# A change to a kernel

A Trainium2 kernel in Tile for eight cores. Each change is traced through the code before it is run; then its result is given, and at the end why.

## The inputs

From the reference program:

~~~python
kernel_name = 'mk_recurrent_d1_jaxref_r8_78caa7'
~~~

The reference program's inputs, by name, type and shape, before any split over the cores:

~~~text
L0_attn_hidden_states: bfloat16 [2, 1024, 512]
L0_attn_in_proj_w: bfloat16 [10304, 512]
L0_attn_conv_weight: bfloat16 [6144, 4]
L0_attn_conv_bias: bfloat16 [6144]
L0_attn_dt_bias: bfloat16 [64]
L0_attn_A_log: bfloat16 [64]
L0_attn_D: bfloat16 [64]
L0_attn_norm_weight: bfloat16 [4096]
L0_attn_out_proj_w: bfloat16 [512, 4096]
L0_ffn_lora_A: bfloat16 [8, 16, 512]
L0_ffn_lora_B: bfloat16 [8, 512, 16]
L0_ffn_W: bfloat16 [512, 512]
L0_ffn_bias: bfloat16 [512]
L0_ffn_lora_weights: bfloat16 [8]
~~~

## The kernel

This version passes the check below.

~~~python
from contextlib import ExitStack
import concourse.bass as bass
from concourse import mybir
from concourse.kernels.custom_comms.mesh import tile_mesh_einops_device
dt = mybir.dt
ALU = mybir.AluOpType
AF = mybir.ActivationFunctionType
BF = dt.bfloat16
F32 = dt.float32
ALL = ("core_a", "core_b", "hbm")
RG = [list(range(8))]
B, L, DM = 2, 1024, 512
NBLK, CPB, Q = 4, 4, 128
LOG_FLOOR = -87.0
NEG = -30000.0
def input_shard_spec():
    return {
        "L0_attn_dt_bias": (ALL,),
        "L0_attn_A_log": (ALL,),
        "L0_attn_D": (ALL,),
        "L0_attn_norm_weight": (ALL,),
        "L0_attn_out_proj_w": (None, ALL),
        "L0_ffn_lora_B": (None, ALL, None),
        "L0_ffn_W": (ALL, None),
        "L0_ffn_bias": (ALL,),
    }
def kernel(tc, ins, outs):
    nc = tc.nc
    V, S, G, T = nc.vector, nc.scalar, nc.gpsimd, nc.tensor
    X = ins["L0_attn_hidden_states"]
    W = ins["L0_attn_in_proj_w"]
    CW, CB_ = ins["L0_attn_conv_weight"], ins["L0_attn_conv_bias"]
    out = outs[0]
    pid = nc.partition_id()
    ET = mybir.EngineType
    with ExitStack() as es:
        cp = es.enter_context(tc.sbuf_pool(name="const", bufs=1))
        wp = es.enter_context(tc.sbuf_pool(name="work", bufs=2))
        kp = es.enter_context(tc.sbuf_pool(name="chunk", bufs=3))
        pmm = es.enter_context(tc.psum_pool(name="pmm", bufs=4))
        psm = es.enter_context(tc.psum_pool(name="psm", bufs=1))
        pa = es.enter_context(tc.psum_pool(name="pa", bufs=2))
        pto = es.enter_context(tc.psum_pool(name="pto", bufs=1))
        xs = [cp.tile([128, CPB, DM], BF, name=f"xs{n}") for n in range(NBLK)]
        xT = [cp.tile([128, CPB * 4, Q], BF, name=f"xT{n}") for n in range(NBLK)]
        wT = {nm: cp.tile([128, 4, r], BF, name=f"wT{nm}") for nm, r in (("c", 128), ("b", 128), ("x", 512), ("z", 512))}
        hb = cp.tile([128, 6, 2, 3 + L], BF, name="hb")
        Gt = cp.tile([128, 16, 128], BF, name="Gt")
        R = cp.tile([128, 8, CPB, 128], BF, name="R")
        ones = cp.tile([128, 128], BF, name="ones")
        mh = cp.tile([128, 4], F32, name="mh")
        eps = cp.tile([128, 1], F32, name="eps")
        sq = cp.tile([128, 512], BF, name="sq")
        w0 = cp.tile([128, 4], F32, name="w0")
        ident = cp.tile([128, 128], BF, name="ident")
        triu = cp.tile([128, 128], BF, name="triu")
        tril = cp.tile([128, 128], BF, name="tril")
        diag = cp.tile([128, 4, 3, 128], BF, name="diag")
        diagBC = cp.tile([128, 2, 4, 128], BF, name="diagBC")
        gm = cp.tile([128, 63], BF, name="gm")
        wdf = cp.tile([128, 4, 72], BF, name="wdf")
        Aneg = cp.tile([128, 8], F32, name="Aneg")
        woT = cp.tile([128, 4, DM], BF, name="woT")
        xcol = cp.tile([128, 16, 64], BF, name="xcol")
        Sst = [cp.tile([128, 512], BF, name=f"Sst{i}") for i in range(2)]
        blk = [dict() for _ in range(NBLK)]
        ck = [dict() for _ in range(16)]
        def load_x(n, c0, c1, eng):
            b, hf = divmod(n, 2)
            eng.dma_start(out=xs[n][:, c0:c1],
                          in_=X[b, hf * 512 + c0 * 128:hf * 512 + c1 * 128, :].rearrange("(c p) d -> p c d", p=128))
        def load_wT(nm, off, rows):
            nc.sync.dma_start_transpose(wT[nm][:], W[bass.ds(pid * rows + off, rows), :])
        def small(name, shape, src, eng):
            t = cp.tile(shape, BF, name=name)
            eng.dma_start(out=t[:], in_=src)
            return t
        bc128 = lambda k, w: ins[k][:].unsqueeze(0).broadcast_to([128, w])
        def pool_diag():
            for bk in range(4):
                G.tensor_tensor(out=diag[:, bk], in0=ident[:].unsqueeze(1).broadcast_to([128, 3, 128]),
                                in1=cwx[:, bk, 1:4].unsqueeze(2).broadcast_to([128, 3, 128]), op=ALU.mult)
            for i, w in enumerate((cwB, cwC)):
                G.tensor_tensor(out=diagBC[:, i], in0=ident[:].unsqueeze(1).broadcast_to([128, 4, 128]),
                                in1=w[:].unsqueeze(2).broadcast_to([128, 4, 128]), op=ALU.mult)
        def pool_mask():
            G.affine_select(out=gm[:], in_=ones[:, 0:63], compare_op=ALU.is_ge, fill=0.0, base=-2,
                            pattern=[[-2, 63]], channel_multiplier=1)
            for cmp, fill, base, pat, cm in (
                    (ALU.is_ge, 0.0, 0, [[0, 8], [1, 128]], -2),
                    (ALU.is_ge, 0.0, 1, [[0, 8], [-1, 128]], 2),
                    (ALU.not_equal, 1.0, -64, [[-1, 8], [0, 128]], 1),
                    (ALU.not_equal, 1.0, -72, [[-1, 8], [0, 128]], 1)):
                G.affine_select(out=R[:, :, 0, :], in_=R[:, :, 0, :], compare_op=cmp, fill=fill, base=base, pattern=pat, channel_multiplier=cm)
        prep = {}
        def prep_small_weights():
            prep["lbT"] = lbT = cp.tile([128, 64], BF, name="lbT")
            pl = psm.tile([128, 512], BF, name="psm")
            T.transpose(pl[:, 0:64], lbs[:].rearrange("o n r -> o (n r)"), ident[0:64, 0:64])
            S.activation(out=lbT[:], in_=pl[:, 0:64], func=AF.Copy, scale=2.0)
        def prep_wdf():
            lbT = prep["lbT"]
            pw = pmm.tile([128, 512], F32, name="pmm")
            pwv = pw[:, 0:288].rearrange("p (k o) -> p k o", k=4)
            for k in range(4):
                ks = slice(k * 128, (k + 1) * 128)
                T.matmul(pwv[:, k, 8:72], lhsT=wf_n[:, ks], rhs=ident[0:64, 0:64], start=True, stop=False)
                T.matmul(pwv[:, k, 8:72], lhsT=la_n[:, ks], rhs=lbT[:], start=False, stop=True)
                T.matmul(pwv[:, k, 0:8], lhsT=wdt_n[:, ks], rhs=ident[0:8, 0:8], start=True, stop=True)
            S.copy(out=wdf[:], in_=pwv)
        def ln_stats(n, cs, mid=None):
            w = len(cs)
            st = wp.tile([128, w, 6], F32, name=f"st{w}")
            mv = wp.tile([128, w, 2], F32, name=f"mv{w}")
            rs = wp.tile([128, w], F32, name=f"rs{w}")
            for i, c in enumerate(cs):
                V.bn_stats(out=st[:, i], in_=xs[n][:, c])
                if mid and i in mid:
                    mid[i]()
            for i, c in enumerate(cs):
                V.bn_aggr(out=mv[:, i], in_=st[:, i])
            if n < 2:
                S.activation(out=rs[:], in_=mv[:, :, 1], func=AF.Ln, bias=eps[:])
                S.activation(out=rs[:], in_=rs[:], func=AF.Exp, scale=-0.5)
            else:
                V.tensor_scalar(out=rs[:], in0=mv[:, :, 1], scalar1=1e-5, scalar2=None, op0=ALU.add)
                G.tensor_tensor(out=rs[:], in0=rs[:], in1=mh[:, 0:w], op=ALU.pow)
            return n, cs, mv, rs
        def ln_norm(n, cs, mv, rs, only):
            for i, c in enumerate(cs):
                if i in only:
                    V.tensor_scalar(out=xs[n][:, c], in0=xs[n][:, c], scalar1=mv[:, i, 0:1], scalar2=rs[:, i:i + 1],
                                    op0=ALU.subtract, op1=ALU.mult)
        def ln_apply(n, cs, mv, rs, split=False):
            if split:
                for h in ((0, 1), (2, 3)):
                    ln_norm(n, cs, mv, rs, h)
                    nc.sync.dma_start_transpose(xT[n][:, h[0] * 4:h[0] * 4 + 8],
                                                xs[n][:, h[0]:h[0] + 2].rearrange("p c d -> p (c d)"))
                return
            ln_norm(n, cs, mv, rs, range(4))
            c0, c1 = cs[0], cs[-1] + 1
            nc.sync.dma_start_transpose(xT[n][:, c0 * 4:c1 * 4], xs[n][:, c0:c1].rearrange("p c d -> p (c d)"))
        def xTk(n, k):
            return xT[n][:].rearrange("p (c k) t -> p c k t", k=4)[:, :, k, :]
        def dtffn(n, later=False):
            d = blk[n]
            if n == 3:
                d["v"] = None
            else:
                d["v"] = cp.tile([128, 8 if n == 2 else CPB, 8], F32, name=f"dtv{n}")
            vt = blk[min(n, 2)]["v"]
            v0 = CPB if n == 3 else 0
            d["fpre"] = cp.tile([128, CPB, 64], F32, name=f"fpre{n}")
            p = psm.tile([128, 512], F32, name="psm")
            pv = p[:, 0:288].rearrange("p (c o) -> p c o", c=CPB)
            for c in range(CPB):
                for k in range(4):
                    T.matmul(pv[:, c, :], lhsT=xT[n][:, c * 4 + k, :], rhs=wdf[:, k, :], start=(k == 0), stop=(k == 3))
            V.tensor_tensor(out=vt[:, v0:v0 + CPB], in0=pv[:, :, 0:8],
                            in1=dtb[:].unsqueeze(1).broadcast_to([128, CPB, 8]), op=ALU.add)
            def fpre():
                V.tensor_tensor(out=d["fpre"][:], in0=pv[:, :, 8:72],
                                in1=fb[:].unsqueeze(1).broadcast_to([128, CPB, 64]), op=ALU.add)
            if later:
                return fpre
            fpre()
        def nle():
            S.preload_act_table_set("natural_log_exp_and_others")
        nch = lambda n: 8 if n == 2 else CPB
        def D_neg(n):
            d = blk[n]
            d["na"] = na = cp.tile([128, nch(n), 8], F32, name=f"dtna{n}")
            V.scalar_tensor_tensor(out=na[:], in0=d["v"][:], scalar=-1.0, in1=d["v"][:], op0=ALU.mult, op1=ALU.min)
        def D_sp(n):
            na = blk[n]["na"]
            S.activation(out=na[:], in_=na[:], func=AF.Exp)
            S.activation(out=na[:], in_=na[:], func=AF.Ln, bias=1.0)
        def D_chain(n, mid=()):
            d = blk[n]
            w = nch(n)
            mk = lambda nm, t=F32: cp.tile([128, w, 8], t, name=f"{nm}{n}")
            v, na = d["v"], d["na"]
            for f in mid:
                f()
            d["dt"] = dtp = mk("dtp")
            V.scalar_tensor_tensor(out=dtp[:], in0=v[:], scalar=0.0, in1=na[:], op0=ALU.max, op1=ALU.add)
            da = mk("da")
            V.scalar_tensor_tensor(out=da[:], in0=dtp[:], scalar=-1.0, in1=Aneg[:].unsqueeze(1).broadcast_to([128, w, 8]),
                                   op0=ALU.mult, op1=ALU.mult)
            V.tensor_scalar(out=da[:], in0=da[:], scalar1=LOG_FLOOR, scalar2=None, op0=ALU.max)
            d["dah"] = dah = cp.tile([128, 2, w, 8], BF, name=f"dah{n}")
            V.tensor_copy(out=dah[:, 0], in_=da[:])
            V.tensor_tensor(out=dah[:, 1], in0=da[:], in1=dah[:, 0], op=ALU.subtract)
            d["ldt"] = ldt = mk("ldt")
            V.tensor_scalar(out=ldt[:], in0=dtp[:], scalar1=1e-18, scalar2=None, op0=ALU.max)
        def D_ldt(n):
            S.activation(out=blk[n]["ldt"][:], in_=blk[n]["ldt"][:], func=AF.Ln)
        def D_cums(n, later=False):
            d = blk[n]
            p = psm.tile([128, 512], F32, name="psm")
            dah = d["dah"]
            w = nch(n)
            W8 = w * 8
            for i, m in enumerate((triu, tril, ones)):
                for j in range(2):
                    T.matmul(p[:, i * W8:(i + 1) * W8], lhsT=m[:], rhs=dah[:, j].rearrange("p c h -> p (c h)"),
                             start=(j == 0), stop=(j == 1))
            cv = p[:, 0:W8].rearrange("p (c h) -> p c h", c=w)
            gs = Gt[:, n * CPB:n * CPB + w]
            q = d["ldt"]
            V.scalar_tensor_tensor(out=q[:], in0=cv, scalar=-1.0, in1=q[:], op0=ALU.mult, op1=ALU.add)
            V.tensor_scalar(out=gs[:, :, 96:104], in0=cv, scalar1=-1.0, scalar2=None, op0=ALU.mult)
            V.scalar_tensor_tensor(out=gs[:, :, 104:112], in0=cv, scalar=-1.0, in1=gs[:, :, 96:104],
                                   op0=ALU.mult, op1=ALU.subtract)
            V.tensor_copy(out=gs[:, :, 64:72], in_=q[:])
            V.tensor_tensor(out=gs[:, :, 72:80], in0=q[:], in1=gs[:, :, 64:72], op=ALU.subtract)
            ewd = cp.tile([128, 3, w, 8], F32, name=f"ewd{n}")
            S.activation(out=ewd[:].rearrange("p a c h -> p (a c h)"), in_=p[:, 0:3 * W8], func=AF.Exp)
            wdt = cp.tile([128, w, 8], BF, name=f"wdt{n}")
            dec = cp.tile([128, w, 8], BF, name=f"dec{n}")
            def post():
                V.tensor_tensor(out=wdt[:], in0=ewd[:, 1], in1=d["dt"][:], op=ALU.mult)
                V.tensor_copy(out=dec[:], in_=ewd[:, 2])
            for m in ((2, 3) if n == 2 else (n,)):
                c0 = (m - n) * CPB
                blk[m]["ewd"] = ewd[:, :, c0:c0 + CPB]
                blk[m]["wdt"] = wdt[:, c0:c0 + CPB]
                blk[m]["dec"] = dec[:, c0:c0 + CPB]
            if later:
                return post
            post()
        def segT(n):
            d = blk[n]
            p = psm.tile([128, CPB, 128], BF, name="psm")
            for c in range(CPB):
                T.transpose(p[:, c, :], Gt[:, n * CPB + c, :], ident[:])
            d["ls"] = ls = wp.tile([128, CPB, 128], BF, name="ls")
            V.tensor_copy(out=ls[:], in_=p[:])
            for i in range(2):
                nc.sync.dma_start(out=R[80 + i:81 + i], in_=ls[96 + 8 * i:104 + 8 * i])
            d["Lm"] = wp.tile([128, CPB, 8, 128], BF, name="Lm")
        def seg(n, q):
            d = blk[n]
            c, i = divmod(q, 2)
            p = pmm.tile([128, 512], F32, name="pmm")
            T.matmul(p[:].rearrange("p (h t) -> p h t", h=4), lhsT=d["ls"][0:82, c, :], rhs=R[0:82, i * 4:(i + 1) * 4, c, :],
                     start=True, stop=True)
            S.activation(out=d["Lm"][:, c, i * 4:(i + 1) * 4, :].rearrange("p h t -> p (h t)"), in_=p[:], func=AF.Exp)
        def inproj(n, i, eng=None):
            b, base = n // 2, (n % 2) * 512
            nm, col = ("x", i) if i < 4 else (("b", 0) if i == 4 else ("c", 0))
            p = pmm.tile([128, 512], F32, name="pmm")
            for k in range(4):
                T.matmul(p[:].rearrange("p (c t) -> p c t", c=CPB), lhsT=wT[nm][:, k, col * 128:(col + 1) * 128],
                         rhs=xTk(n, k), start=(k == 0), stop=(k == 3))
            o = hb[:, i, b, 3 + base:3 + base + 512]
            if eng is V:
                V.tensor_copy(out=o, in_=p[:])
            else:
                S.copy(out=o, in_=p[:])
        def tap0(n, bk):
            b, base = n // 2, (n % 2) * 512
            if "h0" not in blk[n]:
                blk[n]["h0"] = wp.tile([128, 4, 512], BF, name="h0")
            if n == 1 or n and bk < 2:
                S.activation(out=blk[n]["h0"][:, bk], in_=hb[:, bk, b, base:base + 512], func=AF.Identity,
                             scale=w0[:, bk:bk + 1], bias=cbx[:, bk:bk + 1])
            else:
                V.tensor_scalar(out=blk[n]["h0"][:, bk], in0=hb[:, bk, b, base:base + 512], scalar1=cwx[:, bk, 0:1],
                                scalar2=cbx[:, bk:bk + 1], op0=ALU.mult, op1=ALU.add)
        def convbc(n, i, ks=range(4)):
            b, base = n // 2, (n % 2) * 512
            w, bias = (cwB, cbB) if i == 4 else (cwC, cbC)
            if 0 in ks:
                blk[n][f"cv{i}"] = wp.tile([128, 512], F32, name=f"cacc{i}")
            a = blk[n][f"cv{i}"]
            for k in ks:
                src = hb[:, i, b, base + k:base + k + 512]
                if k == 0:
                    V.tensor_scalar(out=a[:], in0=src, scalar1=w[:, 0:1], scalar2=bias[:], op0=ALU.mult, op1=ALU.add)
                else:
                    V.scalar_tensor_tensor(out=a[:], in0=src, scalar=w[:, k:k + 1], in1=a[:], op0=ALU.mult, op1=ALU.add)
        def silubc(n):
            d = blk[n]
            b, base = n // 2, (n % 2) * 512
            for i, nm in ((5, "Cch"), (4, "Bch")):
                d[nm] = t = wp.tile([128, CPB, 128], BF, name=nm)
                tf = t[:].rearrange("p c t -> p (c t)")
                if n < 2:
                    p = pmm.tile([128, 512], F32, name="pmm")
                    for k in range(4):
                        T.matmul(p[:], lhsT=diagBC[:, i - 4, k, :], rhs=hb[:, i, b, base + k:base + k + 512],
                                 start=(k == 0), stop=(k == 3))
                    S.activation(out=tf, in_=p[:], func=AF.Silu, bias=(cbB if i == 4 else cbC)[:])
                else:
                    S.activation(out=tf, in_=d[f"cv{i}"][:], func=AF.Silu)
        def silug(n):
            d = blk[n]
            d["g"] = g = cp.tile([128, CPB, 64], BF, name=f"g{n}")
            S.activation(out=g[:], in_=d["fpre"][:], func=AF.Silu)
        def btok(n):
            d = blk[n]
            p = psm.tile([128, CPB, 128], BF, name="psm")
            for c in range(CPB):
                T.transpose(p[:, c, :], d["Bch"][:, c, :], ident[:])
            d["Btok"] = t = wp.tile([128, CPB, 128], BF, name="Btok")
            V.tensor_copy(out=t[:], in_=p[:])
        ph = lambda ap: ap.rearrange("s (p h) -> s p h", h=8)
        bc = lambda ap: ap.unsqueeze(1).broadcast_to([128, 64, 8])
        def convx(i):
            n, c = divmod(i, CPB)
            b, base = n // 2, (n % 2) * 512
            p = pmm.tile([128, 512], F32, name="pmm")
            pv = p[:].rearrange("s (b q) -> s b q", b=4)
            o = base + c * 128
            for bk in range(4):
                for k in range(4):
                    lt = blk[n]["h0"][:, bk, c * 128:(c + 1) * 128] if k == 0 else hb[:, bk, b, o + k:o + k + 128]
                    T.matmul(pv[:, bk, :], lhsT=lt, rhs=ident[:] if k == 0 else diag[:, bk, k - 1, :],
                             start=(k == 0), stop=(k == 3))
            ck[i]["x"] = x = kp.tile([128, 512], BF, name="xc")
            S.activation(out=x[:].rearrange("s (p h) -> s h p", h=8), in_=p[:].rearrange("s (h p) -> s h p", h=8), func=AF.Silu)
        def zproj(i):
            n, c = divmod(i, CPB)
            p = pmm.tile([128, 512], F32, name="pmm")
            for k in range(4):
                T.matmul(p[:], lhsT=xT[n][:, c * 4 + k, :], rhs=wT["z"][:, k, :], start=(k == 0), stop=(k == 3))
            ck[i]["sz"] = sz = kp.tile([128, 512], BF, name="sz")
            S.activation(out=sz[:], in_=p[:], func=AF.Silu)
        def xD(i):
            e = ck[i]
            e["xD"] = y = kp.tile([128, 512], BF, name="xD")
            G.tensor_tensor(out=ph(y[:]), in0=ph(e["x"][:]), in1=bc(Db[:]), op=ALU.mult)
        def xw(i):
            n, c = divmod(i, CPB)
            if n % 2 == 1 and c == CPB - 1:
                return
            e = ck[i]
            e["xw"] = y = kp.tile([128, 512], BF, name="xw")
            (V if c == 0 and n else G).tensor_tensor(out=ph(y[:]), in0=ph(e["x"][:]), in1=bc(blk[n]["wdt"][:, c, :]), op=ALU.mult)
        def cb(i):
            n, c = divmod(i, CPB)
            d, e = blk[n], ck[i]
            p = psm.tile([128, 512], F32, name="psm")
            T.matmul(p[:, 0:128], lhsT=d["Bch"][:, c, :], rhs=d["Cch"][:, c, :], start=True, stop=True)
            cbm = kp.tile([128, 128], BF, name="cbm")
            V.tensor_tensor(out=cbm[:], in0=p[:, 0:128], in1=triu[:], op=ALU.mult)
            M = d["Lm"][:, c]
            V.tensor_tensor(out=M, in0=M, in1=cbm[:].unsqueeze(1).broadcast_to([128, 8, 128]), op=ALU.mult)
        def yoff(i):
            n, c = divmod(i, CPB)
            e = ck[i]
            if n % 2 == 0 and c == 0:
                e["t2"] = e["xD"]
                return
            p = pa.tile([128, 512], F32, name="pa")
            T.matmul(p[:], lhsT=blk[n]["Cch"][:, c, :], rhs=Sst[n // 2][:], start=True, stop=True)
            t1 = kp.tile([128, 512], BF, name="t1")
            V.tensor_tensor(out=ph(t1[:]), in0=ph(p[:]), in1=bc(blk[n]["ewd"][:, 0, c, :]), op=ALU.mult)
            if not (n % 2 == 1 and c == CPB - 1):
                e["sd"] = sd = kp.tile([128, 512], BF, name="sd")
            e["t2"] = t = kp.tile([128, 512], BF, name="t2")
            (V if i == 15 else G).tensor_tensor(out=t[:], in0=t1[:], in1=e["xD"][:], op=ALU.add)
        def sdec(i):
            n, c = divmod(i, CPB)
            if "sd" in ck[i]:
                V.tensor_tensor(out=ph(ck[i]["sd"][:]), in0=ph(Sst[n // 2][:]), in1=bc(blk[n]["dec"][:, c, :]), op=ALU.mult)
        def state(i):
            n, c = divmod(i, CPB)
            e = ck[i]
            St = Sst[n // 2]
            if n % 2 == 1 and c == CPB - 1:
                return
            p = pa.tile([128, 512], F32, name="pa")
            T.matmul(p[:], lhsT=blk[n]["Btok"][:, c, :], rhs=e["xw"][:], start=True, stop=True)
            if n % 2 == 0 and c == 0:
                V.tensor_copy(out=St[:], in_=p[:])
            else:
                V.tensor_tensor(out=St[:], in0=p[:], in1=e["sd"][:], op=ALU.add)
        def ydiag(i):
            n, c = divmod(i, CPB)
            e = ck[i]
            p = pa.tile([128, 512], F32, name="pa")
            pv = ph(p[:])
            xv = ph(e["x"][:])
            for h in range(8):
                T.matmul(pv[:, :, h], lhsT=blk[n]["Lm"][:, c, h, :], rhs=xv[:, :, h], start=True, stop=True)
            e["p"] = pv
        def ysum(i):
            e = ck[i]
            pv = e["p"]
            e["y"] = y = kp.tile([128, 512], BF, name="y")
            V.tensor_tensor(out=y[:].rearrange("s (h p) -> s p h", h=8), in0=pv, in1=ph(e["t2"][:]), op=ALU.add)
            e["yz"] = yz = kp.tile([128, 512], BF, name="yz")
            V.tensor_tensor(out=yz[:], in0=y[:], in1=e["sz"][:], op=ALU.mult)
        def ynormA(i):
            e = ck[i]
            e["ss"] = ss = kp.tile([128, 1], F32, name="ss")
            S.activation(out=sq[:], in_=e["y"][:], func=AF.Square, accum_out=ss[:])
        def ynormB(i):
            e = ck[i]
            ss = e["ss"]
            V.tensor_scalar(out=ss[:], in0=ss[:], scalar1=1.0 / 512, scalar2=1e-5, op0=ALU.mult, op1=ALU.add)
            e["rr"] = rr = kp.tile([128, 1], F32, name="rr")
            G.tensor_tensor(out=rr[:], in0=ss[:], in1=mh[:, 0:1], op=ALU.pow)
        def yT(i, act):
            e = ck[i]
            p = pto.tile([128, 4, 128], BF, name="pto")
            for k in range(4):
                T.transpose(p[:, k, :], e["yz"][:, k * 128:(k + 1) * 128], ident[:])
            e["yT"] = t = kp.tile([128, 4, 128], BF, name="yT")
            if act:
                S.copy(out=t[:], in_=p[:])
            else:
                V.tensor_copy(out=t[:], in_=p[:])
        def outp(i):
            e = ck[i]
            p = (pto if i < 14 else pmm).tile([128, 512], F32, name="pto" if i < 14 else "pmm")
            for k in range(4):
                T.matmul(p[:], lhsT=e["yT"][:, k, :], rhs=woT[:, k, :], start=(k == 0), stop=(k == 3))
            j, o = piece_of[i]
            if o == 0:
                po_t[j] = wp.tile([128, len(pieces[j]), DM], BF, name="po")
            S.activation(out=po_t[j][:, o, :], in_=p[:], func=AF.Copy, scale=e["rr"][:])
        pieces = [range(0, 4), range(4, 8), range(8, 12), range(12, 14), range(14, 16)]
        piece_of = {}
        for j, r in enumerate(pieces):
            for i in r:
                piece_of[i] = (j, i - r[0])
        po_t = {}
        xch = {}
        def rscat(j, stream=None):
            r = pieces[j]
            xch[j] = s = cp.tile([128, len(r), 64], BF, name=f"rsout{j}")
            tile_mesh_einops_device(tc, s[:], po_t[j][:], reduce="R p c (S f) -> S p c f", op=ALU.add, sizes={"S": 8},
                                    replica_groups=RG, stream=stream)
        def gate(j):
            r = pieces[j]
            w = len(r)
            n, c0 = divmod(r[0], CPB)
            xch[j, "o"] = o = cp.tile([128, w, 64], BF, name=f"o{j}")
            V.tensor_tensor(out=o[:], in0=xch[j][:], in1=blk[n]["g"][:, c0:c0 + w], op=ALU.mult)
            V.tensor_tensor(out=o[:], in0=o[:], in1=xcol[:, r[0]:r[0] + w, :], op=ALU.add)
        def gather(j, stream=None):
            r = pieces[j]
            w = len(r)
            n, c0 = divmod(r[0], CPB)
            f = wp.tile([128, w, 8, 64], BF, name="f")
            tile_mesh_einops_device(tc, f[:], xch[j, "o"][:], repeat="R p c f -> S p c R f", replica_groups=RG, stream=stream)
            b, t0 = n // 2, (n % 2) * 512 + c0 * 128
            nc.sync.dma_start(out=out[b, t0:t0 + w * 128, :].rearrange("(c p) d -> p c d", p=128),
                              in_=f[:].rearrange("p c r f -> p c (r f)"))
        es.enter_context(tc.manual_schedule(engines={ET.PE, ET.Activation, ET.Pool, ET.SP, ET.DVE}))
        load_x(0, 0, 2, nc.sync)
        load_x(0, 2, 4, nc.sync)
        load_wT("c", 9216, 128)
        load_wT("b", 8192, 128)
        load_x(1, 0, 4, nc.sync)
        dtb = small("dtb", [128, 8], bc128("L0_attn_dt_bias", 8), nc.sync)
        alog = small("alog", [128, 8], bc128("L0_attn_A_log", 8), nc.sync)
        fb = small("fb", [128, 64], bc128("L0_ffn_bias", 64), nc.sync)
        load_wT("x", 4096, 512)
        lb_n = small("lb_n", [64, 8, 16], ins["L0_ffn_lora_B"][:, :, :].rearrange("n o r -> o n r"), S)
        lw_b = small("lw_b", [64, 8], ins["L0_ffn_lora_weights"][:].unsqueeze(0).broadcast_to([64, 8]), S)
        wf_n = small("wf_n", [64, DM], ins["L0_ffn_W"][:, :], S)
        nle()
        la_n = small("la_n", [128, DM], ins["L0_ffn_lora_A"][:, :, :].rearrange("n r d -> (n r) d"), S)
        wdt_n = small("wdt_n", [8, DM], W[bass.ds(pid * 8 + 10240, 8), :], S)
        cwC = small("cwC", [128, 4], CW[bass.ds(pid * 128 + 5120, 128), :], G)
        cbC = small("cbC", [128, 1], CB_[bass.ds(pid * 128 + 5120, 128)].unsqueeze(1), G)
        cwB = small("cwB", [128, 4], CW[bass.ds(pid * 128 + 4096, 128), :], G)
        V.memset(ones[:], 1.0)
        V.memset(sq[:], 0.0)
        V.memset(mh[:], -0.5)
        V.memset(eps[:], 1e-5)
        V.memset(hb[:, :, :, 0:3], 0.0)
        V.memset(R[:, :, 0, :], NEG)
        V.memset(Gt[:].rearrange("p c k -> p (c k)").bitcast(dt.uint32), 0)
        V.memset(Gt[:, :, 80:82], -1.0)
        G.affine_select(out=ident[:], in_=ones[:], compare_op=ALU.is_equal, fill=0.0, base=0,
                        pattern=[[-1, 128]], channel_multiplier=1)
        cbB = small("cbB", [128, 1], CB_[bass.ds(pid * 128 + 4096, 128)].unsqueeze(1), G)
        cwx = small("cwx", [128, 4, 4], CW[bass.ds(pid * 512, 512), :].rearrange("(b p) k -> p b k", p=128), G)
        G.affine_select(out=triu[:], in_=ones[:], compare_op=ALU.is_ge, fill=0.0, base=0,
                        pattern=[[1, 128]], channel_multiplier=-1)
        G.affine_select(out=tril[:], in_=ones[:], compare_op=ALU.is_gt, fill=0.0, base=0,
                        pattern=[[-1, 128]], channel_multiplier=1)
        lbs = cp.tile([64, 8, 16], BF, name="lbs")
        G.tensor_tensor(out=lbs[:], in0=lb_n[:], in1=lw_b[:].unsqueeze(2).broadcast_to([64, 8, 16]), op=ALU.mult)
        pool_mask()
        cbx = small("cbx", [128, 4], CB_[bass.ds(pid * 512, 512)].rearrange("(b p) -> p b", p=128), G)
        pool_diag()
        pwarm = pto.tile([128, 512], F32, name="pto")
        def warm(m):
            for q in range(m):
                T.matmul(pwarm[:], lhsT=ones[:], rhs=sq[:], start=True, stop=True)
        def xT_pe(n, c, eng):
            p = pmm.tile([128, 4, 128], BF, name="pmm")
            for k in range(4):
                T.transpose(p[:, k, :], xs[n][:, c, k * 128:(k + 1) * 128], ident[:])
            if eng is S:
                S.copy(out=xT[n][:, c * 4:c * 4 + 4, :], in_=p[:])
            else:
                V.tensor_copy(out=xT[n][:, c * 4:c * 4 + 4, :], in_=p[:])
        warm(13)
        a = ln_stats(0, (0, 1))
        prep_small_weights()
        warm(3)
        b_ = ln_stats(0, (2, 3))
        prep_wdf()
        ln_norm(*a, (0, 1))
        ln_norm(*b_, (0, 1))
        xT_pe(0, 0, S)
        xT_pe(0, 1, S)
        xT_pe(0, 2, S)
        xT_pe(0, 3, V)
        V.tensor_copy(out=Gt[:, :, 0:63], in_=gm[:].unsqueeze(1).broadcast_to([128, 16, 63]))
        fp = []
        def mid0():
            fp.append(dtffn(0, later=True))
            D_neg(0)
            D_sp(0)
            inproj(0, 5)
        def mid1():
            D_chain(0)
            D_ldt(0)
            fp[0]()
            inproj(0, 4)
        V.tensor_scalar(out=Aneg[:], in0=alog[:], scalar1=80.0, scalar2=None, op0=ALU.min)
        S.activation(out=Aneg[:], in_=Aneg[:], func=AF.Exp)
        l1 = ln_stats(1, (0, 1, 2, 3), {0: mid0, 1: mid1})
        inproj(0, 0)
        post0 = D_cums(0, later=True)
        inproj(0, 1)
        _, _, mv1, rs1 = l1
        nb1 = cp.tile([128, 2], F32, name="nb1")
        V.scalar_tensor_tensor(out=nb1[:], in0=mv1[:, 2:4, 0], scalar=-1.0, in1=rs1[:, 2:4], op0=ALU.mult, op1=ALU.mult)
        for c in (2, 3):
            S.activation(out=xs[1][:, c], in_=xs[1][:, c], func=AF.Identity, scale=rs1[:, c:c + 1], bias=nb1[:, c - 2:c - 1])
        ln_norm(*l1, (0,))
        segT(0)
        ln_norm(*l1, (1,))
        xT_pe(1, 0, V)
        xT_pe(1, 1, V)
        xT_pe(1, 2, S)
        xT_pe(1, 3, S)
        post0()
        for c in range(1, CPB):
            V.tensor_copy(out=R[0:80, :, c, :], in_=R[0:80, :, 0, :])
        load_wT("z", 0, 512)
        load_x(2, 0, 4, nc.sync)
        load_x(3, 0, 4, nc.sync)
        nc.sync.dma_start_transpose(woT[:], ins["L0_attn_out_proj_w"][:, :])
        nw = small("nw", [128, 4], ins["L0_attn_norm_weight"][:].rearrange("(b p) -> p b", p=128), nc.sync)
        Db = small("Db", [128, 8], bc128("L0_attn_D", 8), nc.sync)
        inproj(0, 2)
        dtffn(1)
        D_neg(1)
        D_sp(1)
        D_chain(1)
        inproj(0, 3)
        D_ldt(1)
        seg(0, 0)
        seg(0, 1)
        D_cums(1)
        for q in range(2, 6):
            seg(0, q)
        for bk in range(4):
            tap0(0, bk)
        inproj(1, 5, eng=V)
        seg(0, 6)
        seg(0, 7)
        inproj(1, 4, eng=V)
        l2 = ln_stats(2, (0, 1, 2, 3))
        for b in range(2):
            nc.sync.dma_start(out=xcol[:, b * 8:(b + 1) * 8, :],
                              in_=X[b, :, bass.ds(pid * 64, 64)].rearrange("(c p) o -> p c o", p=128))
        V.tensor_copy(out=w0[:], in_=cwx[:, :, 0])
        fill = {0: [(1, 1), (1, 2)], 1: [(1, 3), (2, 5)], 2: [(2, 4)], 3: [(2, 0), (2, 1)], 4: [(2, 2)], 5: [(2, 3)],
                7: [(3, 5), (3, 4)], 8: [(3, 0), (3, 1)], 9: [(3, 2)], 10: [(3, 3)]}
        bcw = ([(5, (0, 1, 2))], [(5, (3,)), (4, (0, 1))], [(4, (2, 3))], [])
        sg = []
        for s in range(16):
            n, c = divmod(s, CPB)
            i, j, k = s, s - 1, s - 2
            A = i < 16
            Bc = 0 <= j < 16
            Cc = 0 <= k < 16
            nx = n + 1 if A and n + 1 < NBLK else None
            nd = n + 2 if A and n + 2 < NBLK else None
            fl = fill.get(s, [])
            ex = nx is not None and c == 3
            pop = lambda m: [sg.pop(0)() for _ in range(min(m, len(sg)))]
            late = c == 0 and A and n
            if Bc:
                yoff(j)
            pop(1)
            if ex:
                convx(i)
                zproj(i)
                nle()
                if s == 3:
                    D_sp(2)
                sg = [(lambda q=q, nx=nx: seg(nx, q)) for q in range(8)]
            if Cc:
                yT(k, act=not ex and not late)
                ynormB(k)
            wait_x = c == 1 and n
            if Bc and not wait_x:
                sdec(j)
                state(j)
            pop(1)
            if s == 0:
                silubc(0)
                convx(0)
                zproj(0)
                xw(0)
                xD(0)
                G.tensor_tensor(out=woT[:], in0=woT[:], in1=nw[:].unsqueeze(2).broadcast_to([128, 4, 512]), op=ALU.mult)
                silug(0)
                inproj(1, 0)
            if A:
                cb(i)
                if s == 0:
                    btok(0)
                    ln_apply(*l2)
            if s == 15:
                gate(2)
                gather(2)
            if late or s == 15:
                ydiag(j)
                ysum(j)
            if late and nx:
                for q in bcw[c]:
                    convbc(nx, *q)
            pop(1)
            if late:
                outp(k)
                pop(8)
                for q in fl:
                    inproj(*q)
            if s == 15:
                zproj(i)
            if A and s and not ex:
                convx(i)
            if A and s:
                xw(i)
                xD(i)
            for jj, r in enumerate(pieces):
                if k == r[-1] + 1:
                    rscat(jj)
                if jj < 2 and k == r[-1] + 4:
                    gather(jj)
            if Bc and wait_x:
                sdec(j)
                state(j)
            if Bc and not late and s != 15:
                ydiag(j)
                ysum(j)
            if s == 3:
                D_chain(2)
            pop(1)
            if Cc and not late:
                outp(k)
            if nx and nx > 1 and c == 1:
                segT(nx)
            if nx and nx > 1 and not late:
                for q in bcw[c]:
                    convbc(nx, *q)
            pop(1)
            if A and not ex and 0 < s < 15:
                zproj(i)
            if Bc:
                ynormA(j)
            for jj, r in enumerate(pieces):
                if jj < 2 and k == r[-1] + 3:
                    gate(jj)
            if s == 2:
                dtffn(2)
            if ex:
                btok(nx)
            if s == 3:
                D_ldt(2)
            if not late:
                for q in fl[:1]:
                    inproj(*q, eng=V if ex else None)
            if ex:
                pop(2)
            if not late:
                for q in fl[1:]:
                    inproj(*q, eng=V if ex else None)
            if s == 3:
                D_cums(2)
            if ex:
                pop(1)
            if s == 1:
                segT(nx)
            if s == 2:
                dtffn(3)
                D_neg(2)
            if nx and c:
                for q in ((), (0, 1), (2, 3), ())[c]:
                    tap0(nx, q)
            if nx and c == 2:
                silubc(nx)
                silug(nx)
            if s == 0:
                l3 = ln_stats(3, (0, 1, 2, 3))
            if s == 1:
                ln_apply(*l3)
        yoff(15)
        ydiag(15)
        yT(14, act=True)
        rscat(3)
        ynormB(14)
        ysum(15)
        ynormA(15)
        outp(14)
        ynormB(15)
        yT(15, act=False)
        outp(15)
        gate(3)
        gather(3, stream=1)
        rscat(4)
        gate(4)
        gather(4, stream=1)
~~~

## The check

Each version is built for the chip and then run in the instruction-level simulator with its race detector on. The run must end, and the outputs must be finite and agree with the reference within bounds. A version can fail by a data race, a semaphore race, a deadlock, NaN or inf, wrong values, a read of memory that it has not written, or a refusal by the build. The simulator fills memory that was never written with NaN and refuses most reads of bytes that still belong to an earlier tile. Tile gives a tile its slot at its first write; tiles of one tag take their slots in the order in which the code first writes them, while other ready work may be reordered; a deadlock over slots is found when the kernel is built. The race detector takes semaphore waits and drains, with what follows from them, as order. Queue order serves between TensorE's matmuls and transposes, except in the row-tile case below; on another engine it does not order a compute instruction's write after an earlier compute instruction's read, whatever the distance. It also counts as data races, when nothing orders them, two engines on one PSUM bank and 32-partition quadrant, reads included; two matmuls from different row tiles of one tiling mode into one bank and quadrant; and two Pool instructions in which different Q7 cores both read or both write the same 16 partitions, the cores being counted from each operand's start partition. A wait on an engine's compute instruction covers its earlier compute instructions. Most reads of SBUF or PSUM bytes last written under another tensor's name are refused, padding included.

## Change 1, to the kernel above

~~~diff
--- before.py
+++ after.py
@@ -455,8 +455,8 @@
         load_x(0, 0, 2, nc.sync)
         load_x(0, 2, 4, nc.sync)
         load_wT("c", 9216, 128)
+        load_x(1, 0, 4, nc.sync)
         load_wT("b", 8192, 128)
-        load_x(1, 0, 4, nc.sync)
         dtb = small("dtb", [128, 8], bc128("L0_attn_dt_bias", 8), nc.sync)
         alog = small("alog", [128, 8], bc128("L0_attn_A_log", 8), nc.sync)
         fb = small("fb", [128, 64], bc128("L0_ffn_bias", 64), nc.sync)
@@ -514,38 +514,37 @@
         xT_pe(0, 0, S)
         xT_pe(0, 1, S)
         xT_pe(0, 2, S)
-        xT_pe(0, 3, V)
-        V.tensor_copy(out=Gt[:, :, 0:63], in_=gm[:].unsqueeze(1).broadcast_to([128, 16, 63]))
-        fp = []
-        def mid0():
-            fp.append(dtffn(0, later=True))
-            D_neg(0)
-            D_sp(0)
-            inproj(0, 5)
-        def mid1():
-            D_chain(0)
-            D_ldt(0)
-            fp[0]()
-            inproj(0, 4)
+        l1 = ln_stats(1, (0, 1, 2, 3), {2: lambda: xT_pe(0, 3, V)})
         V.tensor_scalar(out=Aneg[:], in0=alog[:], scalar1=80.0, scalar2=None, op0=ALU.min)
+        fp0 = dtffn(0, later=True)
+        D_neg(0)
+        D_sp(0)
         S.activation(out=Aneg[:], in_=Aneg[:], func=AF.Exp)
-        l1 = ln_stats(1, (0, 1, 2, 3), {0: mid0, 1: mid1})
-        inproj(0, 0)
-        post0 = D_cums(0, later=True)
-        inproj(0, 1)
+        inproj(0, 5)
         _, _, mv1, rs1 = l1
         nb1 = cp.tile([128, 2], F32, name="nb1")
         V.scalar_tensor_tensor(out=nb1[:], in0=mv1[:, 2:4, 0], scalar=-1.0, in1=rs1[:, 2:4], op0=ALU.mult, op1=ALU.mult)
+        ln_norm(*l1, (0,))
+        D_chain(0)
+        D_ldt(0)
+        fp0()
+        ln_norm(*l1, (1,))
         for c in (2, 3):
             S.activation(out=xs[1][:, c], in_=xs[1][:, c], func=AF.Identity, scale=rs1[:, c:c + 1], bias=nb1[:, c - 2:c - 1])
-        ln_norm(*l1, (0,))
-        segT(0)
-        ln_norm(*l1, (1,))
+        inproj(0, 4)
+        post0 = D_cums(0, later=True)
         xT_pe(1, 0, V)
         xT_pe(1, 1, V)
+        V.tensor_copy(out=Gt[:, :, 0:63], in_=gm[:].unsqueeze(1).broadcast_to([128, 16, 63]))
+        inproj(0, 0)
+        segT(0)
         xT_pe(1, 2, S)
         xT_pe(1, 3, S)
+        inproj(0, 1)
         post0()
+        dtffn(1)
+        D_neg(1)
+        D_sp(1)
         for c in range(1, CPB):
             V.tensor_copy(out=R[0:80, :, c, :], in_=R[0:80, :, 0, :])
         load_wT("z", 0, 512)
@@ -555,20 +554,18 @@
         nw = small("nw", [128, 4], ins["L0_attn_norm_weight"][:].rearrange("(b p) -> p b", p=128), nc.sync)
         Db = small("Db", [128, 8], bc128("L0_attn_D", 8), nc.sync)
         inproj(0, 2)
-        dtffn(1)
-        D_neg(1)
-        D_sp(1)
         D_chain(1)
-        inproj(0, 3)
         D_ldt(1)
         seg(0, 0)
         seg(0, 1)
         D_cums(1)
-        for q in range(2, 6):
+        inproj(0, 3)
+        for q in range(2, 5):
             seg(0, q)
+        inproj(1, 5, eng=V)
+        seg(0, 5)
         for bk in range(4):
             tap0(0, bk)
-        inproj(1, 5, eng=V)
         seg(0, 6)
         seg(0, 7)
         inproj(1, 4, eng=V)
~~~

### Trace

1. Hunks in order.
 - Hunk 1: on the SP queue `load_x(1, 0, 4, nc.sync)` goes ahead of `load_wT("b", ...)`. It touches `xs[1]` and `wT["b"]`.
 - Hunk 2, first part: `mid0` and `mid1` vanish. `ln_stats(1, ...)` now comes first, with `xT_pe(0, 3, V)` inserted after its third `bn_stats` (pmm, `xT[0]`).
 - Hunk 2, second part: `dtffn(0)` (psm), `D_neg`, `D_sp`, `inproj(0, 5)`, `nb1`, two `ln_norm`, `D_chain(0)`, `D_ldt(0)`, `fp0()`, the two Identity activations, `inproj(0, 4)` and `D_cums(0)` are reordered.
 - Hunk 2, third part: the `Gt[:, :, 0:63]` copy goes behind `xT_pe(1, 1, V)`. `inproj(0, 0)`, `segT(0)` and `inproj(0, 1)` interleave with `xT_pe(1, ...)`. `dtffn(1)`, `D_neg(1)`, `D_sp(1)` move ahead of the R copies.
 - Hunk 3: `inproj(0, 3)` moves behind `D_cums(1)`, and `inproj(1, 5, eng=V)` moves between seg 4 and seg 5, ahead of `tap0(0, bk)`.

2. Hunk 1. Does any consumer rely on SP order? `xs[1]` is read by `bn_stats` and `wT["b"]` by `inproj(0, 4)`; each is a tile with its own tracked dependency. All transposes remain on the one SP stream, and the Trainium skill, on DMA, states that a transpose beside ordinary DMAs needs nothing. Neither load waits on compute. Closed.

3. Python names. `fp`, `mid0` and `mid1` are used nowhere after. `fp0` is the closure from `return fpre`, `post0` is still assigned before `post0()`, and `l1` before `_, _, mv1, rs1 = l1`. In `ln_stats`, `if mid and i in mid: mid[i]()` accepts the lambda at key 2. No tile is added and no tile of pool `const` changes shape, so space is unchanged.

4. The psm pool has bufs=1, and `fp0()` reads `pv` late. Is another psm tile first written between `dtffn(0)` and `fp0()`? Between them stand `D_neg(0)`, `D_sp(0)`, the Aneg Exp, `inproj(0, 5)` (pmm), `nb1`, `ln_norm`, `D_chain(0)` and `D_ldt(0)`. None takes psm. The psm order becomes `pl`, dtffn(0), D_cums(0), segT(0), dtffn(1), D_cums(1), then `cb(0)`. `post0` reads only `ewd`, `dt` and SBUF results, so it does not hold the bank. The order of tenants is the same as before.

5. Can the in-order queues cycle? Queues under `manual_schedule`, from `prep_wdf` on:
 - PE: wdf matmuls, xT00, 01, 02, 03, dtffn0, in05, in04, cums0, xT10, xT11, in00, segT0, xT12, xT13, in01, dtffn1, in02, seg0, seg1, cums1, in03, seg2-4, in15, seg5-7, in14.
 - ACT: wdf copy, xT00-02 copies, rs Ln/Exp, D_sp0, Aneg Exp, in05 copy, ldt0, Identity 2 and 3, in04 copy, ewd0 Exp, in00 copy, xT12, xT13, in01 copy, D_sp1, in02 copy, ldt1, seg0-1 Exp, ewd1 Exp, in03 copy, seg2-4, seg5-7.
 - DVE: ln_norms of block 0, bn_stats 0-2, xT03 copy, bn_stats 3, aggr, Aneg min, vt0, neg0, nb1, norm c0, chain0, fpre0, norm c1, cums0 ops, xT10, xT11 copies, Gt copy, ls copy, post0, vt1, fpre1, neg1, R copies, chain1, cums1 ops, in15 copy, tap0 x4, in14 copy.

6. Cross waits, first part. DVE xT03 copy waits for the PE transposes, which need norms already queued earlier on DVE. ACT rs waits for aggr, which waits for the xT03 copy; PE xT03 needs ACT only for its slot, freed by the wdf copy, earlier on ACT. PE dtffn0 needs `wdf` and `xT[0]`; all four copies are ahead. DVE vt0, neg0, then ACT D_sp0, then DVE chain0: each is later than its source. chain0 also needs Aneg, whose Exp is behind D_sp0 on ACT and whose only input is the DVE min queued earlier. No edge points backward.

7. Middle part. PE in04 precedes cums0. cums0 needs `dah` from chain0 and the psm release by fpre0, both DVE items ahead of any DVE item needing cums0. DVE's first cums0 op needs ldt0 from ACT, which waits only for chain0 and, in queue order, the in05 copy. ewd0 Exp sits behind the Identity pair and in04 copy; Identity needs `nb1` and `rs1`, both earlier. segT0 on PE waits for ewd0 Exp and the DVE cums0 ops; nothing PE does between (xT10, xT11, in00) is needed by them. xT10 needs norm c0, xT11 norm c1, and xT12-13 the Identity results: all queued earlier. dtffn1 waits for the ls copy and for copies xT10-13, ahead on DVE and ACT. Closed.

8. pmm with four slots, run by hand in rotation: wdf 0, xT00 1, xT01 2, xT02 3, xT03 0, in05 1, in04 2, xT10 3, xT11 0, in00 1, xT12 2, xT13 3, in01 0, in02 1, seg0 2, seg1 3, in03 0, seg2 1, seg3 2, seg4 3, in15 0, seg5 1, seg6 2, seg7 3, in14 0.
 - First trips: xT03 waits for the wdf copy; in05 for the xT00 copy.
 - Middle: in01 waits for the DVE xT11 copy, which needs only the cums0 ops before it; xT13 waits for the xT10 copy.
 - Last: in15 waits for the ACT in03 copy, which stands behind ewd1 Exp; that waits for cums1 on PE, ahead of in03. in14 waits for the DVE in15 copy. tap0 on DVE stands after in15 and needs in03's `hb` copy, which is earlier on ACT. No cycle.

9. Late Gt copy. Does `segT(0)` read `Gt` columns not yet written? It transposes 128 columns of chunks 0-3. The copy writes 0:63 before `segT(0)`; column 63 and 112:128 come from the memset; 64:80 and 96:112 from D_cums(0); 80:82 from the -1.0 memset. The copy does not overlap the D_cums columns. Closed by the copy standing one line ahead of `inproj(0, 0)` and `segT(0)`.

10. R. The copies write `R[0:80, :, c, :]`; the DMAs of `segT(0)` write rows 80 and 81 for every c. The partitions are disjoint, and seg(0, 0) follows both. `dtffn(1)` moved ahead does not touch R.

11. In-place updates and reads. `ln_norm(*l1, (0,))` and the Identity pair overwrite `xs[1]` after all four `bn_stats` are traced. They touch chunks 0 and 2, 3, so no overlap. `tap0(0, bk)` reads `hb[:, bk, 0, 0:512]`: columns 0:3 from the memset and the rest from in00-in03, all issued before. The moved `inproj(1, 5)` writes `hb[:, 5, 0, 515:1027]`, another region. `inproj(0, 4)` and `inproj(0, 5)` read all of `xT[0]` after its four writes.

12. PSUM sharing. D_cums's bank is read by DVE and by ACT; both are accesses to one tile that Tile serializes within the bank. pmm and psm tiles are distinct banks. Accumulation groups keep their start flags: moved matmul groups stay whole, each with `start=(k == 0)`. Activation functions in the stretch are Copy, Identity, Exp and Ln; the set loaded by `nle()` has exp and ln, and no Silu moves. Arithmetic is unchanged.

13. Weighing. No new operand form, no new tile, every moved read still follows its writer, and the hand-run queues show no cycle. The riskiest access is `fp0()` reading the single psm bank after a longer stretch of code; it closes because `post0 = D_cums(0, later=True)`, the next psm tenant, is traced after `fp0()`. The forecast is a pass.

Verdict before the run: it passes the check (chance of passing: 91 in 100).

### Result

The version passed the check.

## Why change 1 passed

A near version deadlocked:

~~~text
concourse.bass_interp.DeadlockException: Deadlock detected!
Tile psm_368 (needed by I-369, InstMatmult from kernel.py::207) is waiting for a slot of tag 'psm' (without tag= or offset=, a tile's tag is its name) of pool 'psm' (bufs=1); all of that tag's slots are held by psm_316.
If the tiles on a line above must be live at the same time, raise bufs= for their tag or give some of them another tag.
Core 0, ins I-370, InstMatmult from kernel.py::207 deadlocked waiting for instruction I-369, InstMatmult from kernel.py::207 to start in instruction I-370
[cut]
~~~

From that version to this one:

~~~diff
--- before.py
+++ after.py
@@ -528,4 +528,5 @@
         D_chain(0)
         D_ldt(0)
+        fp0()
         ln_norm(*l1, (1,))
         for c in (2, 3):
@@ -541,5 +542,4 @@
         xT_pe(1, 3, S)
         inproj(0, 1)
-        fp0()
         post0()
         dtffn(1)
~~~

The tightest place is the one `psm` slot: `psm = es.enter_context(tc.psum_pool(name="psm", bufs=1))`. `dtffn(0, later=True)` fills it and leaves its second read, the closure `fpre`, for later. In this version `fp0()` is traced before `post0 = D_cums(0, later=True)`, so on the in-order DVE queue the last read of that bank precedes the `D_cums(0)` operations that wait for the next tile in the slot.

The near version traced `fp0()` after `inproj(0, 1)`, behind `D_cums(0)` and `segT(0)`. The `D_cums(0)` matmuls then wait for the slot, the slot waits for `fpre` on DVE, and `fpre` stands behind DVE reads of the `D_cums(0)` result. The message shows this shape: `psm_368` waits at a matmul while `psm_316` holds the only slot. The message names no function, but counted in the printed kernel its line 207 is the matmul in `D_cums`, so `psm_368` is the `D_cums(0)` tile, and `psm_316` is the tenant before it, the `dtffn(0)` tile.

The deciding rule comes from the message and the check: a tile waits until its tag's slot is released. Queue order under `manual_schedule` makes that wait a cycle. In the kernel before the change, `mid1` ran `fp[0]()` before `D_cums(0, later=True)`, the same protection.

On a chip. No chip run of this version is shown, and a pass in the simulator leaves that open.

The trace in hindsight. Step 4 decided it, with step 13 naming the right line. Step 8 is false in "which needs only the cums0 ops before it": the `xT_pe(1, 1, V)` copy also needs its own PE transposes, and the `xT_pe(1, 0, V)` copy stands between on DVE; both are issued earlier, so no cycle follows. Step 12 is false in "each with `start=(k == 0)`": the moved `D_cums(0)` uses `start=(j == 0)`. Step 9 leaves `Gt` columns 82:96 unlisted; the memset writes them. The pass settles the slot and queue-order doubts of steps 4 to 8 for the build and the simulator.

To carry over. When a deferred read of a `bufs=1` PSUM tile is moved under a manual schedule, check that the read is queued before any operation on its engine that waits for the next tile of that tag.
